# A change to a kernel

A Trainium2 kernel in raw Bass. Each change is traced through the code before it is run; then its result is given, and at the end why.

## The inputs

From the reference program:

~~~python
kernel_name = 'mk_gnn_preln_d2_gnn_r8_6b074a'
~~~

The reference program's inputs, by name, type and shape:

~~~text
x: float32 [1250, 512]
src: int32 [21250]
dst: int32 [21250]
edge_attr_128: float32 [21250, 128]
L0_gnn_Wl0: float32 [512, 512]
L0_gnn_bl0: float32 [512]
L0_gnn_Wr0: float32 [512, 512]
L0_gnn_Wl1: float32 [512, 512]
L0_gnn_bl1: float32 [512]
L0_gnn_Wr1: float32 [512, 512]
L1_gnn_W1: float32 [512, 640]
L1_gnn_b1: float32 [512]
L1_gnn_W2: float32 [512, 512]
L1_gnn_b2: float32 [512]
L1_gnn_W_ih: float32 [1536, 512]
L1_gnn_W_hh: float32 [1536, 512]
L1_gnn_b_ih: float32 [1536]
L1_gnn_b_hh: float32 [1536]
L1_gnn_gamma: float32 [512]
L1_gnn_beta: float32 [512]
L1_gnn_run_mean: float32 [512]
L1_gnn_run_var: float32 [512]
~~~

## The kernel

This version passes the check below. Parts that the changes do not touch are left out, as marked.

~~~python
import concourse.bass as bass
from concourse import mybir
from contextlib import ExitStack
P = 128
N = 1250
D = 512
ED = 128
E = 21250
NT = -(-N // P)
NP = NT * P
LAST = N - (NT - 1) * P
KC = D // P
ET = -(-E // P)
FULL = E // P
TAIL = E - FULL * P
TC = 172
ROWS2 = ET - P
EPS = 1e-5
NG = 14
GT = 12
GP = GT // 2
NPAIR = -(-ET // 2)
NQUAD = -(-NPAIR // 2)
PAIRS_OF = [min(GP, NPAIR - g * GP) for g in range(NG)]
def tiles_of(n):
    return min(2, ET - 2 * n)
def gathers_of(b):
    return sum(16 * tiles_of(n) for n in range(b, NPAIR, GB))
BASE_MAX = NP - P
NW = 10
GA = 3
MA = FULL // GA
NA = MA + 1
AW = 32
NWA = NP // AW
A_MAX = NP - AW
TRIPLE_OF = [range(GA * g, min(GA * (g + 1), FULL)) for g in range(NA)]
RB = 4
GENERAL_AT = 20
U_AT = 64
GB = 5
EB = 4
MB = 3
QB = 3
JOBS = [("Wl0", k) for k in range(KC)]
# ... lines 46 to 49 left out
FIRST_H = KC
PHASE_A = len(JOBS)
# ... lines 52 to 71 left out
JOB = {name: i for i, name in enumerate(JOBS)}
LN_CHUNKS = [(0, NT), (0, NT - 2), (NT - 2, NT)]
STAGED = ["Wl0", "Wr0", "Wl1", "Wr1", "W1a", "W2", "hh_r", "ih_r", "ih_n", "hh_n", "ih_z", "hh_z"]
LAST_JOB = {w: JOB[(w, KC - 1)] for w in STAGED}
LAST_JOB["W1a"] = JOB[("W1b", 0)]
SLOT = {"Wl0": "A", "Wr0": "B", "Wl1": "A", "Wr1": "B", "W1a": "A", "W1b": "E", "W2": "B", "hh_r": "A",
        "ih_r": "C", "ih_n": "B", "hh_n": "A", "ih_z": "C", "hh_z": "B"}
def build_gnn(nc, x, src, dst, edge_attr, Wl0, bl0, Wr0, Wl1, bl1, Wr1, W1, b1, W2, b2, W_ih, W_hh,
              b_ih, b_hh, gamma, beta, run_mean, run_var, out, p_table, h_stash, xh_stash):
    f32, f32r, f16, i32 = mybir.dt.float32, mybir.dt.float32r, mybir.dt.float16, mybir.dt.int32
    ALU, ACT, AX = mybir.AluOpType, mybir.ActivationFunctionType, mybir.AxisListType
# ... lines 83 to 86 left out
    with ExitStack() as ctx:
        KB = 1024
        top = [nc.sbuf_base + (-nc.sbuf_base) % 32]
        def region(nbytes):
            at = top[0]
            top[0] += nbytes
            assert top[0] <= nc.sbuf_usable_end, (top[0], nc.sbuf_usable_end)
            return at
        class Part:
            def __init__(self, start, nbytes):
                self.at, self.end = start, start + nbytes
            def __call__(self, name, shape, dt):
                size = mybir.dt.size(dt)
                for s in shape[1:]:
                    size *= s
                size += (-size) % 32
                t = nc.alloc_sbuf_tensor_at(name, shape, dt, offset=self.at)
                self.at += size
                assert self.at <= self.end, (name, self.at - self.end)
                return t
        def part(nbytes):
            return Part(region(nbytes), nbytes)
        misc = part(13 * KB + KB // 4 + 320)
        ident = misc("ident", [P, P], f32)
        iota = misc("iota", [P, P], f32)
        srcI = misc("srcI", [P, TC], i32)
        dstF = misc("dstF", [P, TC], f32)
        tab = misc("tab", [1, 96], i32)
        ones1 = misc("ones1", [P, 1], f32)
        cnt = misc("cnt", [P, NT], f32)
        rcnt = misc("rcnt", [P, NT], f32)
        bn6 = misc("bn6", [P, NT, 6], f32)
        mv = misc("mv", [P, NT, 2], f32)
        ln = misc("ln", [P, 6, NT], f32)
        rstd = misc("rstd", [P, NT], f32)
        shift = misc("shift", [P, NT], f32)
        w1b_at = misc.at
        W1b_hi = misc("W1b_hi", [P, D], f32r)
        W1b_lo = misc("W1b_lo", [P, D], f32r)
        ring = Part(w1b_at, 4 * KB)
        hot_b = [ring(f"hot_b{j}", [P, P], f16) for j in range(RB)]
        hot_k = [ring(f"hot_k{j}", [P, NT * AW], f16) for j in range(RB)]
        W1b_done = Part(w1b_at, 4 * KB)
        bin_b = W1b_done("bin_b", [P, D], f32)
        bhn_b = W1b_done("bhn_b", [P, D], f32)
        b2col = misc("b2col", [P, KC], f32)
        base_b = misc("base_b", [P, NG], f32)
        dstR = misc("dstR", [P, NG * GT], f32)
        keys = misc("keys", [P, NG * GT], f32)
        window = misc("window", [P, NW], f32)
        tab2 = misc("tab2", [1, 32], i32)
        sums = misc("sums", [P, 3, NT], f32)
        feat = part(40 * KB)
        feat_at = feat.at
        hT_hi = feat("hT_hi", [P, NT, D], f32r)
        hT_lo = feat("hT_lo", [P, NT, D], f32r)
        x1 = Part(feat_at, 20 * KB)("x1", [P, NT, D], f32)
        slots = part(32 * KB)
        slot = {s: (slots(f"slot{s}_hi", [P, KC, D], f32r), slots(f"slot{s}_lo", [P, KC, D], f32r))
                for s in "AB"}
        slot["E"] = (W1b_hi, W1b_lo)
        stage = part(10 * KB)("stage", [P, KC, D + ED], f32)
        asum = [stage[:, j, D:D + ED] for j in range(2)]
        big = region(70 * KB)
        sage = Part(big, 70 * KB)
        at_at = sage.at
        AT = sage("AT", [P, NT, NP], f32)
        AT_r = Part(at_at, 50 * KB)("AT_r", [P, NT, NP], f32r)
        u_at = sage.at
        u_hi = sage("u_hi", [P, NT, D], f32r)
        u_all = Part(u_at, 20 * KB)("u_all", [P, NT, D], f32)
        rows = Part(feat_at, 40 * KB)
        dst_i = rows("dst_i", [P, 2, P], i32)
        src_i = rows("src_i", [P, 2, P], i32)
        real_i = rows("real_i", [P, P], i32)
        dst_f = rows("dst_f", [P, 2, P], f32)
        src_f = rows("src_f", [P, 2, P], f32)
        real_f = rows("real_f", [P, P], f32)
        ends = rows("ends", [P, 4], f32)
        ends_w = rows("ends_w", [P, 4, P], f32)
        gends = rows("gends", [P, 4, NG], f32)
        gline = rows("gline", [P, 4], f32)
        from_b = rows("from_b", [P, NG], f32)
        block_i = rows("block_i", [P, 2, P], i32)
        block_f = rows("block_f", [P, 2, P], f32)
        place_f = rows("place_f", [P, 2, P], f32)
        key_f = rows("key_f", [P, 2, P], f32)
        away = rows("away", [P, 4, TC], f32)
        keyW = rows("keyW", [P, TC], f32)
        reach = rows("reach", [P, 5, NA + 1], f32)
        narrow = rows("narrow", [P, 4], f32)
        line = rows("line", [1, 3, ET], f32)
        ordered = rows("ordered", [1, 4], f32)
        def inside(at, nbytes):
            return Part(big + int(at * KB), int(nbytes * KB))
        before = inside(0, 20)
        h2 = before("h2", [P, NT, D], f32)
        m_hi = [inside(8 * j, 4)(f"m_hi{j}", [P, 2 * D], f32r) for j in range(MB)]
        m_lo = [inside(8 * j + 4, 4)(f"m_lo{j}", [P, 2 * D], f32r) for j in range(MB)]
        Racc = inside(24, 22)("Racc", [P, KC, NP], f32)
        edge = inside(44, 26)
        ea = [edge(f"ea{j}", [P, 2, ED], f32) for j in range(EB)]
        eaT_hi = [edge(f"eaT_hi{j}", [P, 4 * P], f32r) for j in range(2)]
        eaT_lo = [edge(f"eaT_lo{j}", [P, 4 * P], f32r) for j in range(2)]
        hot = [edge(f"hot{j}", [P, 2 * P], f32r) for j in range(MB)]
        apart = edge("apart", [P, 2 * P], f32)
        Rtmp = [edge(f"Rtmp{j}", [P, D], f32) for j in range(2)]
        ones_f = edge("ones_f", [P, P], f32)
        diag = [edge(f"diag{j}", [P, P], f32) for j in range(2)]
        RT_lo = inside(0, 20)("RT_lo", [P, KC, NP], f32r)
        RT_hi = inside(46, 20)("RT_hi", [P, KC, NP], f32r)
        in_ta = inside(20, 4)
        ta = [in_ta(f"ta{j}", [P, D], f32) for j in range(2)]
# ... lines 200 to 202 left out
        tc = [gru("tc0", [P, D], f32), inside(66, 2)("tc1", [P, D], f32)]
        xs = part(20 * KB)
        x_at = xs.at
        xt = xs("xt", [P, NT, D], f32)
        u_lo = Part(x_at, 20 * KB)("u_lo", [P, NT, D], f32r)
        rn = Part(x_at, 20 * KB)("rn", [P, NT, D], f32)
        in_xs = Part(x_at, 20 * KB)
        gathered = [in_xs(f"gathered{j}", [P, 2 * D], f32) for j in range(GB)]
        tmps = part(12 * KB)
        tmp_at = tmps.at
        va = [tmps(f"va{j}", [P, D], f32) for j in range(2)]
# ... lines 214 to 216 left out
        za = [tmps(f"za{j}", [P, D], f32) for j in range(2)]
        keyed = Part(za_at, 4 * KB)
        iota16 = keyed("iota16", [P, NT * AW], f16)
        placeF = keyed("placeF", [P, TC], f32)
# ... lines 221 to 224 left out
        one_k = keyed("one_k", [P, NT * AW], f16)
        cntb = Part(ht_at, 5 * KB)("cntb", [P, NP], f32)
        gates = Part(tmp_at, 12 * KB)
        td = [gates(f"td{j}", [P, D], f32) for j in range(2)]
        te = [gates(f"te{j}", [P, D], f32) for j in range(2)]
        tf = [gates(f"tf{j}", [P, D], f32) for j in range(2)]
        bias = part(10 * KB)
        bias_at = bias.at
        bl0_b = bias("bl0_b", [P, D], f32)
# ... lines 234 to 236 left out
        B_b = bias("B_b", [P, D], f32)
        sage_done = Part(bias_at, 4 * KB)
        br_b = sage_done("br_b", [P, D], f32)
        bz_b = sage_done("bz_b", [P, D], f32)
        ps = ctx.enter_context(nc.psum_tensor("ps", [P, 8 * D], f32))
        bank = [ps[:, b * D:(b + 1) * D] for b in range(8)]
        psT = [bank[6], bank[7]]
        psO = bank[4][:, 0:NT * AW]
        psG = [bank[2][:, 0:NT * AW], bank[3][:, 0:NT * AW]]
        psQ = [ps[:, 2 * j * D:2 * (j + 1) * D] for j in range(QB)]
        psR, psE = bank[6], bank[7]
        names = """idx_zero idx_loaded x_loaded const at_zero ends_made rows_made tables ends_bcast
# ... lines 249 to 251 left out
            h2_made p_done p_made xh_made h_stored xh_stored bias_loaded bias_sqrt
            u_lo u_whole sums_made
            racc_zero passed gate again R_all RT_hi RT_lo diag_made cntb_done cntb_out agg_done agg_f agg_hi agg_lo
            r_done r_sum r_made n_done n_hn n_mul n_bias n_sum n_made z_done z_sum z_gate z_diff z_mul
            z_base z_out dve_chain pool_chain gate_bias n_bias_loaded""".split()
        S = {n: ctx.enter_context(nc.semaphore("s_" + n)) for n in names}
        of_edges = "keys_made ea_T ea_hi ea_lo q_done m_in m_hi m_lo apart_made hot_made summed R_out R_T R_added".split()
        S.update((n, ctx.enter_context(nc.semaphore("s_" + n))) for n in of_edges)
        ea_loaded = [ctx.enter_context(nc.semaphore(f"s_ea_loaded{j}")) for j in range(EB)]
        p_gathered = [ctx.enter_context(nc.semaphore(f"s_p_gathered{j}")) for j in range(GB)]
        x_again = [ctx.enter_context(nc.semaphore(f"s_x_again{j}")) for j in range(2)]
        p_stored = [ctx.enter_context(nc.semaphore(f"s_p_stored{j}")) for j in range(2)]
        edge_range = range(S[of_edges[0]].num, ea_loaded[EB - 1].num + 1)
        h_loaded = [ctx.enter_context(nc.semaphore(f"s_h_loaded{j}")) for j in range(2)]
        xh_loaded = [ctx.enter_context(nc.semaphore(f"s_xh_loaded{j}")) for j in range(2)]
        out_stored = [ctx.enter_context(nc.semaphore(f"s_out_stored{j}")) for j in range(2)]
        block = ctx.enter_context(nc.Block())
        def general_rounds(eng):
            eng.wait_ge(S["tab_ready"], 1)
            return (eng.value_load(tab[0:1, 64:65], min_val=1, max_val=NWA),
                    eng.value_load(tab[0:1, 65:66], min_val=1, max_val=ET))
        def passes(eng):
            eng.wait_ge(S["tab2_ready"], 1)
            return eng.value_load(tab2[0:1, 0:1], min_val=1, max_val=NW)
        @block.sync
        def _(sp):
            sp.wait_ge(S["idx_zero"], 2)
            for t, a in ((dst_i, dst), (src_i, src)):
                sp.dma_start(t[:, 0, :], a[0:P * P].rearrange("(t p) -> t p", p=P)).then_inc(S["idx_loaded"], 16)
                sp.dma_start(t[0:FULL - P, 1, :], a[P * P:FULL * P].rearrange("(t p) -> t p", p=P))\
                  .then_inc(S["idx_loaded"], 16)
            sp.dma_start(dst_i[FULL - P:FULL - P + 1, 1, P - TAIL:P], dst[FULL * P:E].unsqueeze(0))\
              .then_inc(S["idx_loaded"], 16)
            sp.dma_start(src_i[FULL - P:FULL - P + 1, 1, :], src[E - P:E].unsqueeze(0)).then_inc(S["idx_loaded"], 16)
            sp.dma_start(real_i[0:FULL - P, :], dst[P * P:FULL * P].rearrange("(t p) -> t p", p=P))\
              .then_inc(S["idx_loaded"], 16)
            sp.dma_start(real_i[FULL - P:FULL - P + 1, :], dst[E - P:E].unsqueeze(0)).then_inc(S["idx_loaded"], 16)
            def stage_weights(w):
                if STAGED.index(w):
                    sp.wait_ge(S["tr_pe"], LAST_JOB[STAGED[STAGED.index(w) - 1]] + 1)
                rows_of = weight_rows[w]
                sp.dma_start(stage[:, :, 0:rows_of.shape[1]], rows_of.rearrange("(b p) k -> p b k", p=P))\
                  .then_inc(S["staged"], 16)
# ... lines 295 to 348 left out
        def _(pool):
            chain = [0]
            def link(ins):
                chain[0] += 1
                ins.then_inc(S["pool_chain"], 1)
                pool.wait_ge(S["pool_chain"], chain[0])
# ... lines 355 to 364 left out
            pool.memset(ones1[:, :], 1.0).then_inc(S["const"], 1)
            pool.memset(AT[:, :, :], 0.0).then_inc(S["at_zero"], 1)
            pool.iota(iota[:, :], pattern=[[1, P]], base=0, channel_multiplier=0,
                      allow_small_or_imprecise_dtypes=True)
# ... lines 369 to 410 left out
        def _(act):
# ... lines 412 to 416 left out
            def ln_root(k):
                act.wait_ge(S["ln_stats"], k + 1)
                a, b = LN_CHUNKS[k]
                act.activation(ln[:, 1, a:b], ln[:, 0, a:b], ACT.Sqrt).then_inc(S["ln_sqrt"], 1)
            def hi_part(name, k):
                j = JOB[(name, k)]
                act.wait_ge(S["tr_pe"], j + 1)
                if name in ("h", "g", "h2"):
                    o = hT_hi[:, k, :]
                elif name == "W1b":
                    o = W1b_hi[:, :]
                else:
                    o = slot[SLOT[name]][0][:, k, :]
                i = psT[j % 2][:, :]
                act.activation(o, i, ACT.Copy).then_inc(S["tr_hi"], 1)
# ... lines 432 to 445 left out
            def make_h(c):
                if c < 2:
                    act.wait_ge(S["ln_ready"], 1)
                else:
                    act.wait_ge(S["tr_pe"], JOB[("h", c - 2)] + 1)
                act.activation(ht[c % 2][:, :], xt[:, c, :], ACT.Relu, bias=shift[:, c:c + 1],
                               scale=rstd[:, c:c + 1]).then_inc(S["h_made"], 1)
# ... lines 453 to 463 left out
            def u_out(layer, n):
                act.wait_ge(S["u_done"], layer * NT + n + 1)
                act.activation(u_hi[:, n, :], bank[n % 2], ACT.Copy).then_inc(S["u_out"], 1)
            for n in range(NT):
                u_out(0, n)
# ... lines 469 to 482 left out
            def reload_x(n):
                act.dma_start(ht[n % 2][0:P if n < NT - 1 else LAST, :], x[n * P:min((n + 1) * P, N), :])\
                   .then_inc(x_again[n % 2], 16)
# ... lines 486 to 498 left out
            def make_h2(n):
                act.activation(h2[:, n, :], x1[:, n, :], ACT.Relu, bias=shift[:, n:n + 1],
                               scale=rstd[:, n:n + 1]).then_inc(S["h2_made"], 1)
            def store_p(n):
                act.wait_ge(S["p_made"], n + 1)
                act.dma_start(p_table[n * P:(n + 1) * P, :], va[n % 2][:, :]).then_inc(p_stored[n % 2], 16)
            def hi_of_edges(q):
                w = P * min(4, ET - 4 * q)
                act.wait_ge(S["ea_T"], q + 1)
                if q >= 2:
                    act.wait_ge(S["q_done"], 2 * q - 2)
                act.activation(eaT_hi[q % 2][:, 0:w], psE[:, 0:w], ACT.Copy).then_inc(S["ea_hi"], 1)
            def relu_messages(n):
                act.wait_ge(S["m_in"], n + 1)
                if n >= MB:
                    act.wait_ge(S["summed"], n - MB + 1)
                w = D * tiles_of(n)
                act.activation(m_hi[n % MB][:, 0:w], psQ[n % QB][:, 0:w], ACT.Relu).then_inc(S["m_hi"], 1)
            def distances(n):
                if n:
                    act.wait_ge(S["hot_made"], n)
                for j in range(tiles_of(n)):
                    act.activation(apart[:, j * P:(j + 1) * P], iota[:, :], ACT.Abs,
                                   bias=dstR[:, 2 * n + j:2 * n + j + 1], scale=-1.0).then_inc(S["apart_made"], 1)
            def one_hot(n):
                act.wait_ge(S["apart_made"], min(2 * (n + 1), ET))
                w = P * tiles_of(n)
                act.activation(hot[n % MB][:, 0:w], apart[:, 0:w], ACT.Relu, bias=1.0, scale=-1.0)\
                   .then_inc(S["hot_made"], 1)
            def take_window(g):
                act.wait_ge(S["summed"], min(GP * (g + 1), NPAIR))
                if g >= 2:
                    act.wait_ge(S["R_T"], g - 1)
                act.activation(Rtmp[g % 2][:, :], psR, ACT.Copy).then_inc(S["R_out"], 1)
# ... lines 533 to 572 left out
            for i in range(6):
                nb, half = i // 2, i % 2
                w = min(D, NP - nb * D)
                act.activation(RT_hi[:, 2 * half:2 * half + 2, nb * D:nb * D + w],
                               Racc[:, 2 * half:2 * half + 2, nb * D:nb * D + w], ACT.Copy).then_inc(S["RT_hi"], 1)
            for i in range(3 * KC):
                nb, oc = i // KC, i % KC
                act.wait_ge(S["agg_f"], i + 1)
                act.wait_ge(S["agg_done"], KC * (nb + 1))
                w = min(D, NP - nb * D)
                act.activation(RT_hi[:, oc, nb * D:nb * D + w], ta[i % 2][:, 0:w], ACT.Copy).then_inc(S["agg_hi"], 1)
                if i == 3:
# ... lines 585 to 612 left out
        def _(dve):
            chain = [0]
            def link(ins):
                chain[0] += 1
                ins.then_inc(S["dve_chain"], 1)
                dve.wait_ge(S["dve_chain"], chain[0])
            dve.wait_ge(S["idx_loaded"], 16 * 8)
            dve.tensor_copy(real_f[0:ROWS2, :], real_i[0:ROWS2, :])
            link(dve.tensor_copy(dst_f[:, :, :], dst_i[:, :, :]))
            dve.tensor_reduce(ends[:, 0:1], dst_f[:, 0, :], AX.X, ALU.min)
            dve.tensor_reduce(ends[:, 1:2], dst_f[:, 0, :], AX.X, ALU.max)
            dve.tensor_reduce(ends[0:ROWS2, 2:3], real_f[0:ROWS2, :], AX.X, ALU.min)
            link(dve.tensor_reduce(ends[0:ROWS2, 3:4], real_f[0:ROWS2, :], AX.X, ALU.max))
            dve.tensor_copy(ends_w[:, 0:2, :], ends[:, 0:2].unsqueeze(2).to_broadcast([P, 2, P]))
            dve.tensor_copy(ends_w[0:ROWS2, 2:4, :], ends[0:ROWS2, 2:4].unsqueeze(2).to_broadcast([ROWS2, 2, P]))\
# ... lines 628 to 634 left out
            dve.wait_ge(S["ends_bcast"], 1)
            for k, op in ((0, ALU.min), (1, ALU.max)):
                t = psT[1][:, k * 256:k * 256 + ET]
                dve.tensor_reduce(reach[:, k, 0:MA], t[:, 0:GA * MA].rearrange("p (g t) -> p g t", t=GA), AX.X, op)
                link(dve.tensor_copy(reach[:, k, MA:MA + 2], t[:, GA * MA:ET]))
            link(dve.tensor_scalar(reach[:, 2, :], reach[:, 0, :], float(A_MAX), None, ALU.min))
            link(dve.tensor_tensor(reach[:, 3, :], reach[:, 1, :], reach[:, 2, :], ALU.subtract))
            link(dve.tensor_reduce(narrow[:, 0:1], reach[:, 3, :], AX.X, ALU.max))
            link(dve.tensor_scalar(narrow[:, 1:2], narrow[:, 0:1], float(AW - 1), None, ALU.is_le))
            dve.tensor_scalar(narrow[:, 2:3], narrow[:, 1:2], -8192.0, 8191.0, ALU.mult, ALU.add)
            link(dve.tensor_scalar(narrow[:, 3:4], reach[:, 2, NA:NA + 1], narrow[:, 1:2], None, ALU.mult))
            link(dve.tensor_scalar(reach[:, 4, :], reach[:, 2, :], narrow[:, 2:3], None, ALU.add))
            dve.wait_ge(S["tables"], 1)
            dve.wait_ge(S["const"], 2)
            dve.tensor_scalar(placeF[:, :], bank[5][:, 256:256 + TC], 1.0, None, ALU.add)
            dve.tensor_scalar(keyF[:, :], bank[5][:, 0:TC], 1.0, None, ALU.add)
            dve.tensor_scalar(from_w[:, :], from_w[:, :], narrow[:, 3:4], None, ALU.add)
            dve.tensor_tensor(keyA[:, :].rearrange("p (g t) -> p g t", t=GA),
                              bank[5][:, 0:NA * GA].rearrange("p (g t) -> p g t", t=GA),
                              reach[:, 4, 0:NA].unsqueeze(2).to_broadcast([P, NA, GA]), ALU.subtract)
            dve.tensor_copy(tab[0:1, 0:NA], reach[0:1, 2, 0:NA])
            dve.tensor_scalar(tab[0:1, 64:65], narrow[0:1, 1:2], float(1 - NWA), float(NWA), ALU.mult, ALU.add)
            dve.tensor_scalar(tab[0:1, 65:66], narrow[0:1, 1:2], float(1 - ET), float(ET), ALU.mult, ALU.add)
            dve.tensor_scalar(tab[0:1, 66:67], narrow[0:1, 1:2], float(ET - 1), None, ALU.mult)
            dve.tensor_copy(tab[0:1, 67:68], narrow[0:1, 3:4]).then_inc(S["tab_ready"], 1)
            def ln_begin(k):
                a, b = LN_CHUNKS[k]
                dve.tensor_scalar(ln[:, 0, a:b], mv[:, a:b, 1], EPS, None, ALU.add).then_inc(S["ln_stats"], 1)
            def ln_finish(k):
                a, b = LN_CHUNKS[k]
                dve.wait_ge(S["ln_sqrt"], k + 1)
                link(dve.reciprocal(ln[:, 2, a:b], ln[:, 1, a:b]))
                link(dve.tensor_tensor(ln[:, 3, a:b], ln[:, 2, a:b], ln[:, 2, a:b], ALU.mult))
                link(dve.tensor_tensor(ln[:, 4, a:b], ln[:, 3, a:b], ln[:, 0, a:b], ALU.mult))
                link(dve.tensor_scalar(ln[:, 5, a:b], ln[:, 4, a:b], -0.5, 1.5, ALU.mult, ALU.add))
                link(dve.tensor_tensor(rstd[:, a:b], ln[:, 5, a:b], ln[:, 2, a:b], ALU.mult))
                dve.scalar_tensor_tensor(shift[:, a:b], mv[:, a:b, 0], -1.0, rstd[:, a:b], ALU.mult, ALU.mult)\
                   .then_inc(S["ln_ready"], 1)
            def lo_part(name, k):
                j = JOB[(name, k)]
                dve.wait_ge(S["tr_hi"], j + 1)
                if name in ("h", "g", "h2"):
                    hi, lo = (t[:, k, :] for t in (hT_hi, hT_lo))
                elif name == "W1b":
                    hi, lo = W1b_hi[:, :], W1b_lo[:, :]
                else:
                    hi, lo = (t[:, k, :] for t in slot[SLOT[name]])
                i = psT[j % 2][:, :]
                dve.tensor_tensor(lo, i, hi.bitcast(f32), ALU.subtract).then_inc(S["tr_lo"], 1)
            def edge_tables():
                dve.wait_ge(S["tables"], 2)
                dve.wait_ge(S["const"], 3)
                dve.tensor_copy(dstF[:, :], psT[0][:, 0:TC])
                dve.tensor_copy(srcI[:, :], psT[0][:, 256:256 + TC])
                link(dve.tensor_copy(line[0:1, 0, :], psT[1][0:1, 0:ET]))
                dve.tensor_tensor(line[0:1, 1, 0:ET - 1], psT[1][0:1, 256:255 + ET], line[0:1, 0, 1:ET], ALU.subtract)
                link(dve.tensor_tensor(line[0:1, 2, 0:ET - 32], psT[1][0:1, 256:224 + ET], line[0:1, 0, 32:ET],
                                       ALU.subtract))
                dve.tensor_reduce(ordered[0:1, 0:1], line[0:1, 1, 0:ET - 1], AX.X, ALU.max)
                link(dve.tensor_reduce(ordered[0:1, 1:2], line[0:1, 2, 0:ET - 32], AX.X, ALU.max))
                link(dve.tensor_scalar(ordered[0:1, 2:3], ordered[0:1, 0:1], 0.0, None, ALU.is_gt))
                dve.scalar_tensor_tensor(tab[0:1, 80:81], ordered[0:1, 1:2], 0.0, ordered[0:1, 2:3], ALU.is_ge, ALU.max)
                full = (NG - 1) * GT
                for k, op in ((0, ALU.min), (1, ALU.max)):
                    t = psT[1][:, k * 256:k * 256 + ET]
                    dve.tensor_reduce(gends[:, k, 0:NG - 1], t[:, 0:full].rearrange("p (g t) -> p g t", t=GT), AX.X, op)
                    link(dve.tensor_reduce(gends[:, k, NG - 1:NG], t[:, full:ET], AX.X, op))
                link(dve.tensor_scalar(base_b[:, :], gends[:, 0, :], float(BASE_MAX), None, ALU.min))
                link(dve.tensor_tensor(gends[:, 2, :], gends[:, 1, :], base_b[:, :], ALU.subtract))
                link(dve.tensor_reduce(gline[:, 0:1], gends[:, 2, :], AX.X, ALU.max))
                link(dve.tensor_scalar(gline[:, 1:2], gline[:, 0:1], float(P - 1), None, ALU.is_le))
                dve.tensor_scalar(tab2[0:1, 0:1], gline[0:1, 1:2], float(1 - NW), float(NW), ALU.mult, ALU.add)
                link(dve.tensor_scalar(from_b[:, :], base_b[:, :], gline[:, 1:2], None, ALU.mult))
                dve.tensor_copy(tab2[0:1, 2:2 + NG], from_b[0:1, :])
                dve.tensor_tensor(keys[:, :].rearrange("p (g t) -> p g t", t=GT),
                                  dstF[:, 0:NG * GT].rearrange("p (g t) -> p g t", t=GT),
                                  from_b[:, :].unsqueeze(2).to_broadcast([P, NG, GT]), ALU.subtract)\
                   .then_inc(S["tab2_ready"], 1)
            def tile_hots(t):
                if t >= RB:
                    dve.wait_ge(S["hot_used"], t - RB + 1)
                dve.tensor_scalar(hot_b[t % RB][:, :], iota16[:, 0:P], placeF[:, t:t + 1], None, ALU.is_equal)
                dve.tensor_scalar(hot_k[t % RB][:, :], iota16[:, :], keyA[:, t:t + 1], None, ALU.is_equal)\
                   .then_inc(S["hot_ready"], 1)
            def add_counts(g):
                base = dve.value_load(tab[0:1, g:g + 1], min_val=0, max_val=A_MAX)
                dve.wait_ge(S["hot_used"], TRIPLE_OF[g][-1] + 1)
                if g:
                    dve.wait_ge(S["a_added"], g)
                else:
                    dve.wait_ge(S["at_zero"], 1)
                if GA * g + GA + 1 > GENERAL_AT:
                    dve.wait_ge(S["one_all"], 1)
                o = AT[:, :, bass.ds(base, AW)]
                dve.tensor_tensor(o, psG[g % 2].rearrange("p (s d) -> p s d", s=NT), o, ALU.add)\
                   .then_inc(S["a_added"], 1)
            def column_sums(n):
                dve.tensor_reduce(asum[n % 2], AT[:, :, n * P:(n + 1) * P].rearrange("p s d -> p d s"), AX.X, ALU.add)\
                   .then_inc(S["asum_made"], 1)
            def counts_of(n):
                dve.wait_ge(S["cnt_done"], n + 1)
                dve.tensor_copy(cnt[:, n:n + 1], bank[n % 2][:, 0:1])
                link(dve.tensor_scalar(rcnt[:, n:n + 1], bank[n % 2][:, 0:1], 1.0, None, ALU.max))
                dve.reciprocal(rcnt[:, n:n + 1], rcnt[:, n:n + 1]).then_inc(S["cnt_out"], 1)
                dve.wait_ge(S["cnt_out"], n + 1)
            def u_lo_of(layer, n):
                dve.wait_ge(S["u_out"], layer * NT + n + 1)
                dve.tensor_tensor(u_lo[:, n, :], bank[n % 2], u_hi[:, n, :].bitcast(f32), ALU.subtract)\
                   .then_inc(S["u_lo"], 1)
            def general_way():
                dve.wait_ge(S["a_added"], (GENERAL_AT - 1) // GA)
                windows_a, tiles_a = general_rounds(dve)
                off = dve.value_load(tab[0:1, 66:67], min_val=0, max_val=ET - 1)
                base_a = dve.value_load(tab[0:1, 67:68], min_val=0, max_val=A_MAX)
                with dve.Fori(0, windows_a) as w:
                    start = from_w[:, bass.ds(w, 1)]
                    dve.tensor_scalar(away[:, 0, :], dstF[:, :], start, None, ALU.subtract)
                    dve.tensor_scalar(away[:, 1, :], keyF[:, :], start, None, ALU.subtract).then_inc(S["one_step"], 1)
                    dve.wait_ge(S["one_step"], w * 4 + 1)
                    dve.tensor_scalar(away[:, 2, :], away[:, 0, :], 0.0, None, ALU.is_ge).then_inc(S["one_step"], 1)
# ... lines 755 to 759 left out
                    with dve.Fori(0, tiles_a) as t:
                        tile = nc.s_assert_within(dve.snap(t + off), 0, ET - 1,
                                                  skip_runtime_bounds_check_because="one of the two is zero")
                        at = nc.s_assert_within(dve.snap(w * AW + base_a), 0, A_MAX,
# ... lines 764 to 766 left out
                        dve.tensor_scalar(one_k[:, :], iota16[:, :], keyW[:, bass.ds(tile, 1)], None, ALU.is_equal)\
                           .then_inc(S["one_ready"], 1)
                        dve.wait_ge(S["one_used"], w * ET + t + 1)
                        dve.wait_ge(S["one_added"], w * ET + t + 1)
                        o = AT[:, :, bass.ds(at, AW)]
                        dve.tensor_tensor(o, psO.rearrange("p (s d) -> p s d", s=NT), o, ALU.add)\
                           .then_inc(S["one_added"], 1)
                dve.drain().then_inc(S["one_all"], 1)
            dve.wait_ge(S["tab_ready"], 1)
            for t in range(FULL):
                tile_hots(t)
                if t >= GA + 1 and t % GA == 1:
# ... lines 779 to 796 left out
                if t >= U_AT + 11 and (t - U_AT - 11) % NT == 0:
                    u_lo_of(0, (t - U_AT - 11) // NT)
            for g in range((FULL - GA - 2) // GA + 1, NA):
                add_counts(g)
            dve.wait_ge(S["a_added"], NA)
            column_sums(0)
            column_sums(1)
            def u_whole(layer):
                dve.wait_ge(S["u_lo"], (layer + 1) * NT)
                with dve.If(exact > 0):
                    for n in range(NT):
                        dve.tensor_tensor(u_all[:, n, :], u_hi[:, n, :].bitcast(f32), u_lo[:, n, :].bitcast(f32),
                                          ALU.add)
                dve.drain().then_inc(S["u_whole"], 1)
# ... lines 811 to 813 left out
            def sage_sum(layer, n):
                dve.wait_ge(S["sv_done"], layer * NT + n + 1)
                if layer == 0 and n >= 2:
                    dve.wait_ge(S["g_made"], n - 1)
                link(dve.tensor_tensor(va[n % 2][:, :], bank[4 + n % 2], (bl0_b, bl1_b)[layer][:, :], ALU.add))
                dve.scalar_tensor_tensor(za[n % 2][:, :], bank[2 + n % 2], rcnt[:, n:n + 1], va[n % 2][:, :],
                                         ALU.mult, ALU.add).then_inc(S["z_made"], 1)
# ... lines 821 to 835 left out
            def stats(n):
                dve.wait_ge(S["x1_made"], n + 1)
                link(dve.bn_stats(bn6[:, n, :], x1[:, n, :]))
                return dve.bn_aggr(mv[:, n, :], bn6[:, n, :])
            for n in range(NT):
                sage_sum(1, n)
                dve.wait_ge(S["z_made"], NT + n + 1)
                dve.wait_ge(x_again[n % 2], 16 * (n // 2 + 1))
                dve.scalar_tensor_tensor(x1[:, n, :], za[n % 2][:, :], 0.0, ht[n % 2][:, :], ALU.max, ALU.add)\
                   .then_inc(S["x1_made"], 1)
                if n < NT - 1:
                    last = stats(n)
                if n < KC:
                    lo_part("W1a", n)
                if n == KC:
                    lo_part("W1b", 0)
                if n == NT - 3:
                    link(last)
                    ln_begin(1)
                    ln_finish(1)
            def lo_of_edges(q):
                w = P * min(4, ET - 4 * q)
                dve.wait_ge(S["ea_hi"], q + 1)
                if q >= 2:
                    dve.wait_ge(S["q_done"], 2 * q - 2)
                dve.tensor_tensor(eaT_lo[q % 2][:, 0:w], psE[:, 0:w], eaT_hi[q % 2][:, 0:w].bitcast(f32),
                                  ALU.subtract).then_inc(S["ea_lo"], 1)
            def add_gathered(n, w):
                dve.wait_ge(S["q_done"], n + 1)
                dve.wait_ge(p_gathered[n % GB], w * gathers_of(n % GB) + 32 * (n // GB) + 16 * tiles_of(n))
                k = D * tiles_of(n)
                dve.tensor_tensor(psQ[n % QB][:, 0:k], psQ[n % QB][:, 0:k], gathered[n % GB][:, 0:k], ALU.add)\
                   .then_inc(S["m_in"], 1)
            def lo_of_messages(n):
                dve.wait_ge(S["m_hi"], n + 1)
                if n >= MB:
                    dve.wait_ge(S["summed"], n - MB + 1)
                w = D * tiles_of(n)
                dve.scalar_tensor_tensor(m_lo[n % MB][:, 0:w], psQ[n % QB][:, 0:w], 0.0,
                                         m_hi[n % MB][:, 0:w].bitcast(f32),
                                         ALU.max, ALU.subtract).then_inc(S["m_lo"], 1)
            def add_window(g, w):
                base = dve.value_load(tab2[0:1, 2 + g:3 + g], min_val=0, max_val=BASE_MAX)
                base = nc.s_assert_within(dve.snap(base + w * P), 0, BASE_MAX,
                                          skip_runtime_bounds_check_because="either is zero")
                dve.wait_ge(S["R_T"], g + 1)
                if g:
                    dve.wait_ge(S["R_added"], g)
                o = Racc[:, :, bass.ds(base, P)]
                dve.tensor_tensor(o, psE.rearrange("p (k n) -> p k n", k=KC), o, ALU.add)\
                   .then_inc(S["R_added" if g < NG - 1 else "R_all"], 1)
            def diagonal(c):
                if c >= 2:
                    dve.wait_ge(S["cntb_done"], c - 1)
                dve.tensor_scalar(diag[c % 2][:, :], ident[:, :], cnt[:, c:c + 1], None, ALU.mult)\
                   .then_inc(S["diag_made"], 1)
            def cntb_copy(q):
                w = min(D, NP - q * D)
                dve.wait_ge(S["cntb_done"], min(NT, KC * (q + 1)))
                dve.tensor_copy(cntb[:, q * D:q * D + w], bank[(3, 4, 2)[q]][:, 0:w]).then_inc(S["cntb_out"], 1)
# ... lines 896 to 952 left out
            def agg_lo(i):
                nb, oc = i // KC, i % KC
                w = min(D, NP - nb * D)
                dve.wait_ge(S["agg_hi"], i + 1)
                dve.tensor_tensor(RT_lo[:, oc, nb * D:nb * D + w], ta[i % 2][:, 0:w],
                                  RT_hi[:, oc, nb * D:nb * D + w].bitcast(f32), ALU.subtract)\
                   .then_inc(S["agg_lo"], 1)
            for i in range(3 * KC):
                nb, oc = i // KC, i % KC
                w = min(D, NP - nb * D)
                dve.wait_ge(S["agg_done"], i + 1)
                if i >= 2:
# ... lines 965 to 1001 left out
            def n_sum(n):
                dve.wait_ge(S["n_bias"], n + 1)
                if n >= 2:
                    dve.wait_ge(S["n_made"], n - 1)
                dve.tensor_tensor(te[n % 2][:, :], bank[2 + n % 2], ta[n % 2][:, :], ALU.add).then_inc(S["n_sum"], 1)
# ... lines 1007 to 1042 left out
        def _(pe):
# ... lines 1044 to 1046 left out
            for q, (lo, hi) in enumerate(((0, 2), (1, 3))):
                pe.matmul(psT[1][:, q * 256:q * 256 + P], ends_w[:, lo, :], ident[:, :], start=True, stop=True)
                last = pe.matmul(psT[1][:, q * 256 + P:q * 256 + ET], ends_w[0:ROWS2, hi, :],
                                 ident[0:ROWS2, 0:ROWS2], start=True, stop=True)
            last.then_inc(S["ends_bcast"], 1)
            pe.wait_ge(S["rows_made"], 1)
            for o, one, two_of in ((bank[5], key_f, place_f), (psT[0], dst_f, src_f)):
                for q, rows_f in enumerate((one, two_of)):
                    pe.transpose(o[:, q * 256:q * 256 + P], rows_f[:, 0, :], ident[:, :])
                    last = pe.transpose(o[:, q * 256 + P:q * 256 + TC], rows_f[0:two, 1, :], ident[0:two, 0:two])
                last.then_inc(S["tables"], 1)
            def job(name, k):
                j = JOB[(name, k)]
# ... lines 1060 to 1063 left out
                for b in range(KC):
# ... lines 1065 to 1070 left out
                    else:
                        i = stage[:, b, k * P:(k + 1) * P]
                    last = pe.transpose(psT[j % 2][:, b * P:(b + 1) * P], i, ident[:, :])
                last.then_inc(S["tr_pe"], 1)
            def product(o, lhs, rhs, start=True, stop=True):
                for kc in range(KC):
                    for p, (a, b) in enumerate(((0, 0), (0, 1), (1, 0))):
                        last = pe.matmul(o, lhs[a](kc), rhs[b](kc), start=start and kc == 0 and p == 0,
                                         stop=stop and kc == KC - 1 and p == 2)
                return last
            def nodes(t, n):
                if t is RT:
                    return tuple((lambda kc, y=y: y[:, kc, n * P:(n + 1) * P]) for y in t)
                return tuple((lambda kc, y=y: y[:, n, kc * P:(kc + 1) * P]) for y in t)
            def weights(name):
                return tuple((lambda kc, y=y: y[:, kc, :]) for y in slot[SLOT[name]])
            hT, RT = (hT_hi, hT_lo), (RT_hi, RT_lo)
            def count_tile(t):
                g = t // GA
                if t % GA == 0 and g >= 2:
                    pe.wait_ge(S["a_added"], g - 1)
                pe.wait_ge(S["hot_ready"], t + 1)
                pe.matmul(psG[g % 2], hot_b[t % RB][:, :], hot_k[t % RB][:, :], start=t == TRIPLE_OF[g][0],
                          stop=t == TRIPLE_OF[g][-1]).then_inc(S["hot_used"], 1)
            def general_way():
                windows_a, tiles_a = general_rounds(pe)
                pe.sem_inc(S["one_added"], 1)
                with pe.Fori(0, windows_a) as w:
                    with pe.Fori(0, tiles_a) as t:
                        pe.wait_ge(S["one_ready"], w * ET + t + 1)
                        pe.matmul(psO, one_b[:, :], one_k[:, :], start=True, stop=True).then_inc(S["one_used"], 1)
            def step_u(n, kc):
                if kc == 0:
                    if n >= 2:
                        pe.wait_ge(S["u_lo"], n - 1)
                    pe.wait_ge(S["tr_lo"], JOB[("h", n)] + 1)
                for p, (a, b) in enumerate(((0, 0), (0, 1), (1, 0))):
                    last = pe.matmul(bank[n % 2], nodes(hT, n)[a](kc), weights("Wl0")[b](kc),
                                     start=kc == 0 and p == 0, stop=kc == KC - 1 and p == 2)
                if kc == KC - 1:
                    last.then_inc(S["u_done"], 1)
            pe.wait_ge(S["const"], 2)
            for t in range(FULL):
                count_tile(t)
                if t == GENERAL_AT:
                    general_way()
                if t in (22, 23):
                    job("Wl0", t - 22)
                if t in (30, 31):
                    job("Wl0", t - 28)
                if 35 <= t < 35 + 2 * (PHASE_A - FIRST_H) and t % 2:
                    name, k = JOBS[FIRST_H + (t - 35) // 2]
                    if name == "h":
                        pe.wait_ge(S["h_made"], k + 1)
                    job(name, k)
                if t >= U_AT and (t - U_AT) % NT in (0, 2, 5, 7) and (t - U_AT) // NT < NT:
                    step_u((t - U_AT) // NT, (0, 2, 5, 7).index((t - U_AT) % NT))
            def product_u(layer, n):
                i = layer * NT + n
                pe.wait_ge(S["u_lo"], i - 1)
                pe.wait_ge(S["tr_lo"], JOB[("g", n)] + 1)
                product(bank[n % 2], nodes(hT, n), weights(f"Wl{layer}")).then_inc(S["u_done"], 1)
            def product_sv(layer, n):
                i = layer * NT + n
                if n == 0:
                    pe.wait_ge(S["tr_lo"], LAST_JOB[f"Wr{layer}"] + 1)
                if i >= 2:
                    pe.wait_ge(S["z_made"], i - 1)
                product(bank[4 + n % 2], nodes(hT, n), weights(f"Wr{layer}"))
                if n == 0:
                    pe.wait_ge(S["u_whole"], layer + 1)
                if layer == 0:
                    pe.wait_ge(S["asum_made"], n + 1)
                    if n >= 2:
                        pe.wait_ge(S["cnt_out"], n - 1)
                    pe.matmul(bank[n % 2][:, 0:1], asum[n % 2], ones1[:, :], start=True, stop=True)\
                      .then_inc(S["cnt_done"], 1)
                o = bank[2 + n % 2]
                with pe.If(exact > 0):
                    for s in range(NT):
                        last = pe.matmul(o, AT[:, s, n * P:(n + 1) * P], u_all[:, s, :],
                                         start=s == 0, stop=s == NT - 1)
                    last.then_inc(S["sv_done"], 1)
                with pe.Else():
                    for s in range(NT):
                        pe.matmul(o, AT_r[:, s, n * P:(n + 1) * P], u_hi[:, s, :], start=s == 0, stop=False)
                        last = pe.matmul(o, AT_r[:, s, n * P:(n + 1) * P], u_lo[:, s, :],
                                         start=False, stop=s == NT - 1)
                    last.then_inc(S["sv_done"], 1)
            exact = pe.value_load(tab[0:1, 80:81], min_val=0, max_val=1)
            for n in range(NT):
                if n < KC:
                    job("Wl1", n)
                product_sv(0, n)
                if n:
                    pe.wait_ge(S["g_made"], n)
                    job("g", n - 1)
            for n in range(NT):
                product_u(1, n)
                if n == 0:
                    pe.wait_ge(S["g_made"], NT)
                    job("g", NT - 1)
                if n < KC:
                    job("Wr1", n)
            for n in range(NT):
                if n < KC:
                    job("W1a", n)
                if n == KC:
                    job("W1b", 0)
                product_sv(1, n)
            def transpose_edges(q):
                pairs = range(2 * q, min(2 * q + 2, NPAIR))
                for n in pairs:
                    pe.wait_ge(ea_loaded[n % EB], 16 * (n // EB + 1))
                if q >= 1:
                    pe.wait_ge(S["ea_lo"], q)
                turned = (2 * q - 3 - 3) // GP
                if turned > 0:
                    pe.wait_ge(S["R_added"], turned)
                for n in pairs:
                    for j in range(tiles_of(n)):
                        k = 2 * (n % 2) + j
                        last = pe.transpose(psE[:, k * P:(k + 1) * P], ea[n % EB][:, j, :], ident[:, :])
                last.then_inc(S["ea_T"], 1)
            def multiply_edges(n):
                q = n // 2
                hi, lo = (t[q % 2][:, n % 2 * 2 * P:(n % 2 + 1) * 2 * P] for t in (eaT_hi, eaT_lo))
                pe.wait_ge(S["ea_lo"], q + 1)
                if n >= QB:
                    pe.wait_ge(S["m_lo"], n - QB + 1)
                for j in range(tiles_of(n)):
                    o, e = psQ[n % QB][:, j * D:(j + 1) * D], slice(j * P, (j + 1) * P)
                    pe.matmul(o, hi[:, e], W1b_hi[:, :], start=True, stop=False)
                    pe.matmul(o, hi[:, e], W1b_lo[:, :], start=False, stop=False)
                    last = pe.matmul(o, lo[:, e], W1b_hi[:, :], start=False, stop=True)
                last.then_inc(S["q_done"], 1)
            def sum_messages(n):
                g, i = n // GP, n % GP
                pe.wait_ge(S["m_lo"], n + 1)
                pe.wait_ge(S["hot_made"], n + 1)
                if i == 0 and g:
                    pe.wait_ge(S["R_out"], g)
                for j in range(tiles_of(n)):
                    h = hot[n % MB][:, j * P:(j + 1) * P]
                    pe.matmul(psR, h, m_hi[n % MB][:, j * D:(j + 1) * D], start=i == 0 and j == 0, stop=False)
                    last = pe.matmul(psR, h, m_lo[n % MB][:, j * D:(j + 1) * D],
                                     start=False, stop=i == PAIRS_OF[g] - 1 and j == tiles_of(n) - 1)
                last.then_inc(S["summed"], 1)
            def turn_window(g):
                pe.wait_ge(S["R_out"], g + 1)
                pe.wait_ge(S["ea_lo"], min((GP * (g + 1) + 6) // 2, NQUAD))
                for b in range(KC):
                    last = pe.transpose(psE[:, b * P:(b + 1) * P], Rtmp[g % 2][:, b * P:(b + 1) * P], ident[:, :])
                last.then_inc(S["R_T"], 1)
            def job_h2(n):
                pe.wait_ge(S["h2_made"], n + 1)
                job("h2", n)
# ... lines 1228 to 1243 left out
            def state_part(n, kc):
                for p, (a, b) in enumerate(((0, 0), (0, 1), (1, 0))):
                    pe.matmul(bank[n % 2], nodes(hT, n)[a](kc), weights("hh_r")[b](kc),
                              start=kc == 0 and p == 0, stop=False)
            pe.wait_ge(S["p_made"], NT)
            pe.wait_ge(S["cntb_out"], 3)
# ... lines 1250 to 1274 left out
            for i in range(3 * KC):
                nb, oc = i // KC, i % KC
                w = min(D, NP - nb * D)
                if i >= 4:
                    pe.wait_ge(S["agg_f"], i - 3)
                for kc in range(KC):
                    if oc == 0 and kc % 2 == 0:
                        pe.wait_ge(S["RT_lo"], 2 * nb + kc // 2 + 1)
                    for p, (a, b) in enumerate(((0, 0), (0, 1), (1, 0))):
                        last = pe.matmul(bank[2 + i % 4][:, 0:w], w2[a][:, kc, oc * P:(oc + 1) * P],
                                         RT[b][:, kc, nb * D:nb * D + w], start=kc == 0 and p == 0,
                                         stop=kc == KC - 1 and p == 2)
                last.then_inc(S["agg_done"], 1)
                if 4 <= i < 4 + KC:
                    job("ih_r", i - 4)
            def r_state(n):
                if n >= 2:
                    pe.wait_ge(S["r_sum"], n - 1)
                product(bank[n % 2], nodes(hT, n), weights("hh_r"), stop=False)
            pe.wait_ge(S["tr_lo"], LAST_JOB["ih_r"] + 1)
            pe.wait_ge(S["agg_f"], 3 * KC)
            pe.wait_ge(S["agg_lo"], 3 * KC)
            for n in range(NT):
                if n >= 2:
                    r_state(n)
                product(bank[n % 2], nodes(RT, n), weights("ih_r"), start=False).then_inc(S["r_done"], 1)
                if n < KC:
                    job("ih_n", n)
            def n_input(n):
                if n >= 2:
                    pe.wait_ge(S["n_sum"], n - 1)
                product(bank[2 + n % 2], nodes(RT, n), weights("ih_n"))
# ... lines 1307 to 1317 left out
            def z_input(n):
                if n >= 2:
                    pe.wait_ge(S["z_sum"], n - 1)
                product(bank[n % 2], nodes(RT, n), weights("ih_z"), stop=False)
            pe.wait_ge(S["r_sum"], NT)
            for n in range(2):
# ... lines 1324 to 1327 left out
            for n in range(NT):
                if n >= 2:
                    z_input(n)
                product(bank[n % 2], nodes(hT, n), weights("hh_z"), start=False).then_inc(S["z_done"], 1)
_INS = ['x', 'src', 'dst', 'edge_attr_128', 'L0_gnn_Wl0', 'L0_gnn_bl0', 'L0_gnn_Wr0', 'L0_gnn_Wl1', 'L0_gnn_bl1',
        'L0_gnn_Wr1', 'L1_gnn_W1', 'L1_gnn_b1', 'L1_gnn_W2', 'L1_gnn_b2', 'L1_gnn_W_ih', 'L1_gnn_W_hh',
        'L1_gnn_b_ih', 'L1_gnn_b_hh', 'L1_gnn_gamma', 'L1_gnn_beta', 'L1_gnn_run_mean', 'L1_gnn_run_var']
def kernel(**inputs):
# ... lines 1336 to 1338 left out
    from concourse.bass_utils import run_bass_kernel_spmd as _run
    nc = _bacc.Bacc("TRN2", target_bir_lowering=False, num_devices=1)
    arrays, args = {}, []
    for name in _INS:
        a = _np.ascontiguousarray(inputs[name])
        arrays[f"in_{name}"] = a
        args.append(nc.dram_tensor(f"in_{name}", a.shape, _mybir.dt.from_np(a.dtype), kind="ExternalInput").ap())
    f32 = _mybir.dt.float32
    args.append(nc.dram_tensor("out_0", (N, D), f32, kind="ExternalOutput").ap())
    args.append(nc.dram_tensor("p_table", (NP, D), f32, kind="Internal").ap())
    args.append(nc.dram_tensor("h_stash", (P, NT, D), f32, kind="Internal").ap())
    args.append(nc.dram_tensor("xh_stash", (P, NT, D), f32, kind="Internal").ap())
# ... lines 1351 to 1354 left out
~~~

## The check

Each version is built for the chip and then run in the instruction-level simulator with its race detector on. The run must end, and the outputs must be finite and agree with the reference within bounds. A version can fail by a data race, a semaphore race, a deadlock, NaN or inf, wrong values, a read of memory that it has not written, or a refusal by the build. The simulator fills memory that was never written with NaN and refuses most reads of bytes that still belong to an earlier tile.

## Change 1, to the kernel above

~~~diff
--- before.py
+++ after.py
@@ -687,11 +687,12 @@
                 dve.tensor_copy(dstF[:, :], psT[0][:, 0:TC])
                 dve.tensor_copy(srcI[:, :], psT[0][:, 256:256 + TC])
                 link(dve.tensor_copy(line[0:1, 0, :], psT[1][0:1, 0:ET]))
-                dve.tensor_tensor(line[0:1, 1, 0:ET - 1], psT[1][0:1, 256:255 + ET], line[0:1, 0, 1:ET], ALU.subtract)
-                link(dve.tensor_tensor(line[0:1, 2, 0:ET - 32], psT[1][0:1, 256:224 + ET], line[0:1, 0, 32:ET],
+                dve.tensor_tensor(line[0:1, 1, 0:FULL - 1], psT[1][0:1, 256:255 + FULL], line[0:1, 0, 1:FULL],
+                                  ALU.subtract)
+                link(dve.tensor_tensor(line[0:1, 2, 0:FULL - 31], psT[1][0:1, 256:225 + FULL], line[0:1, 0, 31:FULL],
                                        ALU.subtract))
-                dve.tensor_reduce(ordered[0:1, 0:1], line[0:1, 1, 0:ET - 1], AX.X, ALU.max)
-                link(dve.tensor_reduce(ordered[0:1, 1:2], line[0:1, 2, 0:ET - 32], AX.X, ALU.max))
+                dve.tensor_reduce(ordered[0:1, 0:1], line[0:1, 1, 0:FULL - 1], AX.X, ALU.max)
+                link(dve.tensor_reduce(ordered[0:1, 1:2], line[0:1, 2, 0:FULL - 31], AX.X, ALU.max))
                 link(dve.tensor_scalar(ordered[0:1, 2:3], ordered[0:1, 0:1], 0.0, None, ALU.is_gt))
                 dve.scalar_tensor_tensor(tab[0:1, 80:81], ordered[0:1, 1:2], 0.0, ordered[0:1, 2:3], ALU.is_ge, ALU.max)
                 full = (NG - 1) * GT
~~~

### Trace

1. One hunk, in `edge_tables` on the vector queue.
 - `line[0:1, 1, ...]`: length `ET - 1` becomes `FULL - 1`; it reads `psT[1]` (bank 7) and `line[0:1, 0, ...]`.
 - `line[0:1, 2, ...]`: length `ET - 32` becomes `FULL - 31`, shift 32 becomes 31.
 - The two `tensor_reduce` lines into `ordered[0:1, 0:2]` take the new lengths.
 - No semaphore, link or allocation changes.

2. Constants: 21250 = 166·128 + 2, so FULL = 166, TAIL = 2, ET = 167, ROWS2 = 39. First subtraction: `256:255 + FULL` is 256:421, 165 columns; `1:FULL` is 165; the output `0:165` is 165. Second: `256:225 + FULL` is 256:391, 135 columns; `31:166` is 135; the output is 135. The reductions read 0:165 and 0:135. All shapes agree and lie inside the 167-wide rows.

3. Are the bytes written? PE puts the minima at columns 0:128 and 128:167 of `psT[1]`, the maxima at 256:384 and 384:423. The last read columns are 420 and 390. `line[0:1, 0, :]` is copied under a `link` over 0:ET before either subtraction. Each subtraction has one PSUM input and one SBUF input, within the Trainium skill's limit of one PSUM tensor input per VectorE instruction.

4. Same-engine ordering: the second subtraction is still wrapped in `link`, and so is the second reduction. Is the unlinked first subtraction safe before its reduction? The linked second subtraction stands between them, and the vector queue waits for its increment, which also covers the first subtraction, issued earlier on the same queue. The chain number still goes up by one at each link.

5. Meaning of the dropped element. Old t = 165 compared max[165] with min[166]. Tile 166's entry comes from `real_i[FULL - P:...] <- dst[E - P:E]`, the last 128 edges, of which 126 belong to tile 165. With sorted destinations spanning several nodes there, max[165] − min[166] is positive, hence `ordered[0:1, 2:3]` = 1 and `tab[0:1, 80:81]` = 1. The new range ends at max[164] − min[165]. Sorted inputs can therefore now give exact = 0 and take `pe.Else()`; unsorted inputs with an inversion between full tiles still give 1. The inputs' order is not printed, so both branches need a check.

6. Does exact = 0 guard the count size? It requires max[t] < min[t+31] for every tested t. A destination then touches at most 31 consecutive full tiles: 31·128 = 3968 edges, plus 2 tail edges, 3970. The old shift of 32 permitted 32·128 = 4096. The tail left out of the order test is paid for by the smaller shift. The entries of `AT_r` are nonnegative integers below 4096; typical edges per node are 17, so they are small integers in practice.

7. Else operands: for n = 0, s = 0..9, `AT_r[:, s, 0:128]` against `u_hi[:, s, :]` with start at s = 0, then `u_lo` with stop at s = 9; n = 5 and n = 9 differ in the slice, up to 1280, and in the output bank. `AT_r` covers `AT`'s same 50 KiB, all zeroed by the memset. `u_hi` and `u_lo` have ten tiles each. The sum equals AT·(u_hi + u_lo) up to rounding, the same value that `u_all` gives. The instruction was already built, since both branches are emitted.

8. Ordering in Else: `u_whole` waits for `u_lo` ≥ 10·(layer + 1), and its drain increments outside the If, so PE's wait for `layer + 1` is met either way. Every `u_lo` follows its `u_out`, which covers `u_hi`. The counts: DVE waits for `a_added` ≥ NA before the column sums, and PE waits for `asum_made`. Each branch increments `sv_done` once per n, 20 in all, so `sage_sum` is fed.

9. Can layer 1 overwrite `u_hi` while layer 0's Else still reads it? `product_u(1, 0)` is issued after all of `product_sv(0, ...)`, and the skill states that matmuls complete in program order. Its `u_done` releases `u_out(1, 0)`, then `u_lo`. A later tenant of `u_lo`'s bytes, `gathered`, lies downstream of p_made, hence of x1, `z_made` and `sv_done`. This closes the reuse of `u_hi`, and that of `u_lo` by `gathered`.

10. DVE's own load of exact is in lines left out; nothing is inferred there. The writing of `tab[0:1, 80:81]` is unchanged in place and dependence.

11. Weighing: no printed line fails. The riskiest new access is the Else read of `u_lo` and `AT_r`, closed by `pe.wait_ge(S["u_whole"], layer + 1)` together with `asum_made`. The remaining doubt is the numerics of that branch, which the 31-tile limit answers. The forecast is a pass.

Verdict before the run: it passes the check (chance of passing: 90 in 100).

### Result

The version read memory that it had not written, or went out of bounds.

~~~text
RuntimeError: Attempt to read data for sbuf tensor AT_r_90 (id: 47) accessed memory that's potentially conflicting with
  - AT_89 (line 103, 
~~~

## Trying a fix

The message, cut after "(line 103,", refuses a read of tensor `AT_r_90` because its bytes still belong to `AT_89`. `AT_r` is placed at `at_at` over `AT`, but the memset and `add_counts` write only `AT`, and no printed line writes `AT_r`. With sorted destinations the overlapping last row used to force `exact` = 1. The shorter ranges, `FULL - 1` and `FULL - 31`, now give 0, so `pe.Else()` runs its `AT_r` matmuls. One repair is to write `AT_r` before that read. Later `column_sums` calls still read `AT`, so a conversion of the whole tensor comes too early. Each block must be converted after its own sums and before `asum_made`. Converting only when `exact` is 0 keeps large counts unrounded. `u_hi` and `u_lo` have their own writers.

~~~diff
--- before.py
+++ after.py
@@ -731,6 +731,11 @@
                    .then_inc(S["a_added"], 1)
             def column_sums(n):
-                dve.tensor_reduce(asum[n % 2], AT[:, :, n * P:(n + 1) * P].rearrange("p s d -> p d s"), AX.X, ALU.add)\
-                   .then_inc(S["asum_made"], 1)
+                dve.wait_ge(S["tab2_ready"], 1)
+                unordered = dve.value_load(tab[0:1, 80:81], min_val=0, max_val=1)
+                link(dve.tensor_reduce(asum[n % 2], AT[:, :, n * P:(n + 1) * P].rearrange("p s d -> p d s"),
+                                       AX.X, ALU.add))
+                with dve.If(unordered < 1):
+                    dve.tensor_copy(AT_r[:, :, n * P:(n + 1) * P], AT[:, :, n * P:(n + 1) * P])
+                dve.drain().then_inc(S["asum_made"], 1)
             def counts_of(n):
                 dve.wait_ge(S["cnt_done"], n + 1)
~~~

Each block of `AT_r` gains a writer after the last `AT` read of that block, and the drain raises `asum_made` once per n in both branches, so PE's matmul of block n waits for it. Counts below 4096 should survive the conversion. The wait on `tab2_ready` should be met, since `edge_tables` must precede `general_way`'s read of `dstF`. The doubts are the `< 1` condition, a left-out reader of `AT`, and the numerics of the branch. A pass is likelier than not. Chance of passing: 77 in 100.

The patched version passed the check.

The run confirms that writing each `AT_r` block before PE reads it satisfies the check; no chip ran the patched version. Counts stay below 4096 there, so the in-place copy should change no value, and the patch then only quiets the ownership check: the matmuls read the same counts from the same bytes. That later `column_sums` calls read `AT`, and that `edge_tables` comes before `general_way`, were guesses at left-out lines.

## Why change 1 failed

The check's text gives the rule: most reads of bytes that still belong to an earlier tile are refused. Before the change the branch that reads the alias likely did not run. The counts are zeroed, added and waited for through `a_added` and `asum_made` before the matmuls, so the code shows only the checker objecting (chip not run).

The trace in hindsight. Step 7 went wrong: "`AT_r` covers `AT`'s same 50 KiB, all zeroed by the memset." The size is right (10 · 1280 · 4 = 51200 bytes), but the step took written bytes for bytes written under the name being read. Listing the writers by name would have shown the difference.

The same step's "already built, since both branches are emitted" shows nothing about execution: the reads of a branch that is not taken have not been checked.

Step 11 named the right access and closed it with semaphores, which order events and leave ownership as it was. The patched version adds the missing write before `asum_made`. Steps 5 and 6 hold: the removed overlap can open the branch, and 31 · 128 + 2 = 3970 stands.

To carry over. When a change to a condition can start a branch that had not been running, list for each operand the tensor name that last wrote its bytes; where the simulator tracks ownership, most reads through an alias over the same bytes need an earlier write under that alias, placed after the last use of the data written there through the old name.
